# A change to a kernel

A Trainium2 kernel in raw Bass. Each change is traced through the code before it is run; then its result is given, and at the end why.

## The inputs

From the reference program:

~~~python
kernel_name = 'mk_adj_preln_d2_adj_r2_1d5219'
_drawn_inputs = setup_inputs
def setup_inputs(seed: int=0):
    np.random.seed(seed)
    _w = jnp.asarray
    def _rec_inputs():
        import jax
        import jax.numpy as jnp
        _gk = jax.random.key(seed)
        x = -0.0002928 + 1 * jax.random.normal(jax.random.fold_in(_gk, 1), (2048, 256), jnp.float32)
        _a = jax.random.bernoulli(jax.random.fold_in(_gk, 2), 0.0078125, (2048, 2048))
        _a = jnp.logical_or(_a, jnp.swapaxes(_a, -1, -2))
        _a = jnp.logical_or(_a, jnp.eye(2048, dtype=bool))
        _af = _a.astype(jnp.float32)
        _af = _af * jax.random.uniform(jax.random.fold_in(_gk, 3), (2048, 2048), jnp.float32, 0.05, 1000000000.0)
        adj = _af
        return (x, adj)
    x, adj = _rec_inputs()
    def _L0_gnn_setup():
        import jax, jax.numpy as jnp
        import numpy as np
        N_HEADS = 4
        N_HIDDEN = 256
        SLOPE = 0.01
        NEG = -1000000000.0
        key = jax.random.key(seed)
        k1, k2, k3, k4 = jax.random.split(key, 4)
        N, F_IN = (4096, 256)
        h = jax.random.normal(k1, (N, F_IN), dtype=jnp.float32)
        W = jax.random.normal(k2, (F_IN, N_HIDDEN * N_HEADS), dtype=jnp.float32) * 0.05
        a = jax.random.normal(k3, (N_HEADS, 2 * N_HIDDEN, 1), dtype=jnp.float32) * 0.05
        adj_mat = jnp.where(jax.random.uniform(k4, (N, N)) < 0.01, 0.0, NEG).astype(jnp.float32)
        return {'h': h, 'adj_mat': adj_mat, 'W': W, 'a': a}
    _L0_gnn_all = _L0_gnn_setup()
    _L0_gnn_in = {k: v for k, v in _L0_gnn_all.items() if k in ('W', 'a')}
    del _L0_gnn_all
    def _L1_gnn_setup():
        import jax, jax.numpy as jnp
        import numpy as np
        N = 4096
        F_IN = 256
        F_OUT = 256
        DENSITY = 0.01
        key = jax.random.key(seed)
        k_x, k_adj, k_w, k_b = jax.random.split(key, 4)
        input_features = jax.random.normal(k_x, (N, F_IN), dtype=jnp.float32)
        adj = (jax.random.uniform(k_adj, (N, N)) < DENSITY).astype(jnp.float32)
        idx = jnp.arange(N)
        adj = adj.at[idx, idx].set(1.0)
        W = jax.random.normal(k_w, (F_IN, F_OUT), dtype=jnp.float32) / np.sqrt(F_IN)
        b = jax.random.normal(k_b, (F_OUT,), dtype=jnp.float32) * 0.01
        return {'input_features': input_features, 'adj': adj, 'W': W, 'b': b}
    _L1_gnn_all = _L1_gnn_setup()
    _L1_gnn_in = {k: v for k, v in _L1_gnn_all.items() if k in ('W', 'b')}
    del _L1_gnn_all
    return {'x': x, 'adj': adj, 'L0_gnn_W': _L0_gnn_in['W'], 'L0_gnn_a': _L0_gnn_in['a'], 'L1_gnn_W': _L1_gnn_in['W'], 'L1_gnn_b': _L1_gnn_in['b']}
def setup_inputs(seed=0):
    import zlib
    import numpy as np
    out = dict(_drawn_inputs(seed))
    spreads = {}
    factors = {'L1_gnn_b': 6.897}
    for name, (base, spread) in spreads.items():
        noise = np.random.default_rng([zlib.crc32(name.encode()), seed]).standard_normal(out[name].shape)
        drawn = base * np.exp(spread * noise) if base else spread * noise
        out[name] = jnp.asarray(drawn.astype(out[name].dtype))
    for name, factor in factors.items():
        out[name] = (out[name] * factor).astype(out[name].dtype)
    return out
~~~

## The kernel

This version passes the check below. Parts that the changes do not touch are left out, as marked.

~~~python
from contextlib import ExitStack
import concourse.bass as bass
from concourse import mybir
P = 128
N = 2048
F = 256
HEADS = 4
NB = N // P
FK = F // P
UNITS = NB * HEADS
CH = N // 2
CB = CH // P
SLOPE = 0.01
EPS = 1e-5
# ... lines 15 to 25 stand in the diff
    with ctx:
        where = {"": (nc.sbuf_base + 63) // 64 * 64}
        def size(shape, dt):
# ... lines 29 to 35 stand in the diff
            where[""] = at + (size(shape, dt) + 31) // 32 * 32
            assert where[""] <= nc.sbuf_usable_end, name
            return nc.alloc_sbuf_tensor_at(name, shape, dt, offset=at)
        def alias(name, shape, dt, over, skip=0):
            return nc.alloc_sbuf_tensor_at(name, shape, dt, offset=where[over] + skip)
        D = place("dst_rows", [P, HEADS, N], fp32)
        AT = place("mask_t", [P, NB, N], u8)
        H = place("h_split", [P, NB, 2 * F], f32r)
        W = place("w0_split", [P, FK, HEADS, 2 * F], f32r)
# ... lines 45 to 50 stand in the diff
        UT = place("u_t", [P, 2, F], f32r)
        W1 = place("w1", [P, FK, F], fp32)
        B1 = place("b1_rows", [P, F], fp32)
        XR = place("x_res", [P, F], fp32)
        XS = place("x_sum", [P, F], fp32)
        X1 = place("x1", [P, F], fp32)
        HN1 = place("x1_norm", [P, F], fp32)
# ... lines 58 to 63 stand in the diff
        rinv = place("row_inv", [P, HEADS], fp32)
        stat = place("stat", [P, 6], fp32)
        mv = place("mean_var", [P, 2], fp32)
        veps = place("var_eps", [P, 1], fp32)
        rstd = place("rstd", [P, 1], fp32)
        power = place("power", [P, NB], fp32)
        deg = place("deg", [P, NB], fp32)
        rdeg = place("rdeg", [P, NB], fp32)
        XA = alias("x_all", [P, NB, F], fp32, "logits")
        WR = alias("w0_raw", [P, FK, HEADS, F], fp32, "adj_dst")
# ... lines 74 to 96 stand in the diff
        def sem(name):
            return ctx.enter_context(nc.semaphore(name))
        x_in = [sem(f"x_in{g}") for g in range(4)]
        w0_in, a0_in, w1_in, b1_in = sem("w0_in"), sem("a0_in"), sem("w1_in"), sem("b1_in")
# ... lines 101 to 113 stand in the diff
        probs_ready = sem("probs_ready")
        rinv_ready = sem("rinv_ready")
        chunk_transposed = sem("chunk_transposed")
        hi_ready, lo_ready = sem("hi_ready"), sem("lo_ready")
        chunk_multiplied = sem("chunk_multiplied")
# ... lines 119 to 125 stand in the diff
        norm1_ready, h1_transposed, h1_ready, hid_summed, hid_ready = (
            sem("norm1_ready"), sem("h1_transposed"), sem("h1_ready"), sem("hid_summed"),
            sem("hid_ready"))
        hid_hi_ready, hid_lo_ready = sem("hid_hi_ready"), sem("hid_lo_ready")
# ... lines 130 to 137 stand in the diff
            for ib in range(first):
# ... lines 139 to 142 left out
        def final(ib):
            return isinstance(ib, int) and ib == NB - 1
        block = ctx.enter_context(nc.Block())
        @block.sync
        def _(sp):
            for g in range(4):
                sp.dma_start(XA[:, 4 * g:4 * g + 4, :], blocks(x)[:, 4 * g:4 * g + 4, :]).then_inc(x_in[g], 16)
            sp.dma_start(AB[:, :, :].rearrange("p h d -> p (h d)"), a0.rearrange("h d o -> (h d o)").partition_broadcast(P)).then_inc(a0_in, 16)
            sp.dma_start(WR[:, :, :, :], w0.rearrange("(k p) (h d) -> p k h d", p=P, h=HEADS)).then_inc(w0_in, 16)
# ... lines 152 to 167 stand in the diff
                if not isinstance(ib, int) or ib >= 1:
# ... lines 169 to 184 stand in the diff
                    store(2 * pair + j, j)
            for j in range(2):
                sp.wait_ge(out_stored[j], 8 * NB)
        @block.gpsimd
        def _(pool):
            nc.gpsimd.memset(ident[:, :], 0.0).then_inc(zeroed, 1)
            nc.gpsimd.memset(power[:, :], -0.5).then_inc(power_ready, 1)
# ... lines 192 to 211 stand in the diff
                pool.wait_ge(veps_ready, b + 1)
# ... lines 213 to 253 stand in the diff
                                     bias=src[:, bass.ds(u, 1)]).then_inc(relu_ready, 1)
            def exp(u, h):
                act.wait_ge(logits_ready, u + 1)
                if not isinstance(u, int) or u >= HEADS:
                    act.wait_ge(rinv_ready, u - HEADS + 1)
                nc.scalar.activation(E[:, h % 2, :], E[:, h % 2, :], ACT.Exp, scale=-1.0,
                                     bias=nmax[:, h:h + 1], accum_out=rsum[:, h:h + 1]).then_inc(probs_ready, 1)
# ... lines 261 to 265 left out
            def u_half(v, h):
                act.wait_ge(rinv_ready, v + 1)
                if not isinstance(v, int) or v >= 1:
                    act.wait_ge(u_ready, v)
                act.wait_ge(chunk_multiplied, 2 * v + 2)
                nc.scalar.activation(UH[:, :], ACC[h % 2][:, F:2 * F], ACT.Copy,
                                     scale=rinv[:, h:h + 1]).then_inc(half_ready, 1)
            def ut_high(v):
                if not isinstance(v, int) or v >= 1:
                    act.wait_ge(w_multiplied, v)
                act.wait_ge(u_transposed, v + 1)
                nc.scalar.activation(UT[:, 0, :], PM[:, 0:F], ACT.Copy).then_inc(ut_hi_ready, 1)
            def h1_relu(b):
                if not isinstance(b, int) or b >= 1:
                    act.wait_ge(hid_summed, b)
                act.wait_ge(h1_transposed, b + 1)
                nc.scalar.activation(HT1[:, :, :], PM[:, 0:F].rearrange("p (k c) -> p k c", k=FK),
                                     ACT.Relu).then_inc(h1_ready, 1)
# ... lines 284 to 299 stand in the diff
                    relu_term(u + 3, (h + 3) % 4)
# ... lines 301 to 307 left out
            def body(ib):
# ... lines 309 to 332 stand in the diff
                    act.wait_ge(out_sum_ready, ib - 1)
                act.wait_ge(out_summed, ib + 1)
                if not isinstance(ib, int):
                    act.sem_inc(passed_act, 1)
                nc.scalar.activation(OH[:, j, :], ACC[j][:, F:2 * F], ACT.Copy,
                                     scale=rdeg[:, bass.ds(ib, 1)]).then_inc(out_half_ready, 1)
# ... lines 339 to 342 left out
            with act.Fori(1, NB // 2 - 1) as pair:
                for j in range(2):
                    out_half(2 * pair + j, j)
                    cast(2 * pair + j + 2, j)
            for j in range(2):
                out_half(NB - 2 + j, j)
        @block.tensor
# ... lines 350 to 356 stand in the diff
                    for k in range(FK):
                        c = (b * FK + k) * P
# ... lines 359 to 389 stand in the diff
                    last = nc.tensor.transpose(PP[m][:, j * P:(j + 1) * P], E[:, e, c:c + P], ident[:, :])
                last.then_inc(chunk_transposed, 1)
            def multiply(k, h, c):
                n = (2 * h + c) % 4
                acc = ACC[h % 2]
# ... lines 395 to 403 left out
            def transpose_u(v):
                pe.wait_ge(u_ready, v + 1)
                for k in range(FK):
                    last = nc.tensor.transpose(PM[:, k * P:(k + 1) * P], U[:, k * P:(k + 1) * P], ident[:, :])
                last.then_inc(u_transposed, 1)
            def multiply_w(v, h):
                pe.wait_ge(ut_hi_ready, v + 1)
                for k in range(FK):
                    nc.tensor.matmul(PO[:, :], UT[:, 0, k * P:(k + 1) * P], W[:, k, h, :],
                                     start=(h == 0 and k == 0), stop=False)
                pe.wait_ge(ut_lo_ready, v + 1)
                for k in range(FK):
                    last = nc.tensor.matmul(PO[:, F:2 * F], UT[:, 1, k * P:(k + 1) * P], W[:, k, h, 0:F],
                                            start=False, stop=(h == HEADS - 1 and k == FK - 1))
                last.then_inc(w_multiplied, 1)
            def transpose_h1(b):
                pe.wait_ge(norm1_ready, b + 1)
                for k in range(FK):
                    last = nc.tensor.transpose(PM[:, k * P:(k + 1) * P], HN1[:, k * P:(k + 1) * P], ident[:, :])
                last.then_inc(h1_transposed, 1)
            def hidden(b):
                pe.wait_ge(h1_ready, b + 1)
                for k in range(FK):
                    last = nc.tensor.matmul(PM[:, 0:F], HT1[:, k, :], W1[:, k, :],
                                            start=(k == 0), stop=(k == FK - 1))
                last.then_inc(hid_summed, 1)
            def slot(ib, h):
                u = 4 * ib + h
                m0, m1 = chunk_buffers(h)
                if has(u + 1):
                    pe.wait_ge(probs_ready, u + 2)
                    pe.wait_ge(lo_ready, 2 * u + 2 if h in (0, 3) else 2 * u + 1)
                    transpose_chunk((u + 1, 0), (h + 1) % 2, m0)
# ... lines 437 to 450 stand in the diff
                    elif h == 3:
                        pe.wait_ge(mask_ready, 2 * ib + 3)
                    else:
                        pe.wait_ge(lo_ready, 2 * u + 2)
                    transpose_chunk((u + 1, 1), (h + 1) % 2, m1)
# ... lines 456 to 480 stand in the diff
            def body(ib):
# ... lines 482 to 510 stand in the diff
        @block.vector
        def _(vec):
            chain = [0]
            def link(ins):
# ... lines 515 to 568 stand in the diff
                    vec.sem_inc(passed_vec, 1)
                nc.vector.tensor_tensor_reduce(out=E[:, h % 2, :], in0=E[:, h % 2, :], in1=B[:, h % 2, :],
                                               scale=-1.0, scalar=3.0e38, op0=ALU.add, op1=ALU.min,
                                               accum_out=nmax[:, h:h + 1]).then_inc(logits_ready, 1)
# ... lines 573 to 579 left out
            def u_sum(v, h):
                if not isinstance(v, int) or v >= 1:
                    vec.wait_ge(u_transposed, v)
                vec.wait_ge(half_ready, v + 1)
                nc.vector.scalar_tensor_tensor(U[:, :], ACC[h % 2][:, 0:F], rinv[:, h:h + 1], UH[:, :],
                                               ALU.mult, ALU.add).then_inc(u_ready, 1)
            def ut_low(v):
# ... lines 587 to 596 stand in the diff
                if not isinstance(b, int) or b >= 1:
                    vec.wait_ge(x1_stored, 16 * b)
                nc.vector.tensor_tensor(XS[:, :], PO[:, F:2 * F], XR[:, :], ALU.add).then_inc(x_sum_ready, 1)
                vec.wait_ge(x_sum_ready, b + 1)
                nc.vector.tensor_tensor(X1[:, :], PO[:, 0:F], XS[:, :], ALU.add).then_inc(x1_ready, 1)
# ... lines 602 to 608 left out
                nc.vector.tensor_scalar(veps[:, :], mv[:, 1:2], EPS, None, ALU.add).then_inc(veps_ready, 1)
            def norm1(b):
                vec.wait_ge(rstd_ready, b + 1)
                if not isinstance(b, int) or b >= 1:
                    vec.wait_ge(h1_transposed, b)
# ... lines 614 to 638 stand in the diff
                    low(2 * u + 3, (2 * h + 3) % 4, m1)
# ... lines 640 to 645 stand in the diff
            low(0, 0, 1)
            low(1, 1, 0)
            mask(0, 1, 1)
            def body(ib):
# ... lines 650 to 660 stand in the diff
                vec.wait_ge(deg_ready, ib + 1)
# ... lines 662 to 676 stand in the diff
                if not isinstance(ib, int) or ib >= 2:
# ... lines 678 to 715 left out
~~~

## The check

Each version is built for the chip and then run in the instruction-level simulator with its race detector on. The run must end, and the outputs must be finite and agree with the reference within bounds. A version can fail by a data race, a semaphore race, a deadlock, NaN or inf, wrong values, a read of memory that it has not written, or a refusal by the build. The simulator fills memory that was never written with NaN and refuses most reads of bytes that still belong to an earlier tile.

## Change 1, to the kernel above

~~~diff
--- before.py
+++ after.py
@@ -15,11 +15,13 @@
 def gnn_kernel(nc, x, adj, w0, a0, w1, b1, out):
     fp32 = mybir.dt.float32
     f32r = mybir.dt.float32r
+    bf16 = mybir.dt.bfloat16
     u8 = mybir.dt.uint8
     ALU = mybir.AluOpType
     ACT = mybir.ActivationFunctionType
     x1_dram = nc.dram_tensor("x1_scratch", (N, F), fp32, kind="Internal").ap()
     hid_dram = nc.dram_tensor("hidden_scratch", (N, F), fp32, kind="Internal").ap()
+    dst_dram = nc.dram_tensor("dst_scratch", (HEADS, NB, P), fp32, kind="Internal").ap()
     def blocks(t):
         return t.rearrange("(b p) f -> p b f", p=P)
     ctx = ExitStack()
@@ -29,7 +31,7 @@
             n = 1
             for s in shape[1:]:
                 n *= s
-            return n * {fp32: 4, f32r: 4, u8: 1}[dt]
+            return n * {fp32: 4, f32r: 4, bf16: 2, u8: 1}[dt]
         def place(name, shape, dt):
             at = where[""]
             where[name] = at
@@ -45,6 +47,7 @@
         E = place("logits", [P, 2, N], fp32)
         B = place("adj_dst", [P, 2, N], fp32)
         ADJ = place("adj_rows", [P, N], fp32)
+        MR = place("mask_rows", [P, N], bf16)
         PT = place("probs_t", [P, 4, 2, CH], f32r)
         U = place("u_rows", [P, F], fp32)
         UH = place("u_half", [P, F], fp32)
@@ -58,6 +61,7 @@
         HT1 = place("h1_t", [P, FK, P], fp32)
         HID = place("hidden", [P, F], fp32)
         ident = place("ident", [P, P], fp32)
+        ident_b = place("ident_b", [P, P], bf16)
         src = place("src_bias", [P, UNITS], fp32)
         nmax = place("neg_max", [P, HEADS], fp32)
         rsum = place("row_sum", [P, HEADS], fp32)
@@ -74,23 +78,32 @@
         AB = alias("a_rows", [P, HEADS, 2 * F], fp32, "adj_dst", 4 * N)
         HT = alias("h_t", [P, FK, N], fp32, "probs_t")
         o = 4 * FK * N
-        WDB = alias("wa_dst_cols", [P, FK, HEADS, P], fp32, "probs_t", o)
-        o += 4 * FK * HEADS * P
         WA = alias("wa", [P, FK, 2, HEADS], fp32, "probs_t", o)
         o += 4 * FK * 2 * HEADS
         JUNK = alias("junk", [P, F], fp32, "probs_t", o)
         o += 4 * F
         ST = alias("x_stats", [P, NB, 6], fp32, "probs_t", o)
         o += 4 * NB * 6
-        LN = alias("ln_terms", [P, 8, NB], fp32, "probs_t", o)
-        HIN = alias("hidden_in", [P, NB, F], fp32, "logits")
-        X1R = alias("x1_in", [P, NB, F], fp32, "adj_dst")
+        MV = alias("x_mean_var", [P, NB, 2], fp32, "probs_t", o)
+        o += 4 * NB * 2
+        VE = alias("x_var_eps", [P, NB], fp32, "probs_t", o)
+        o += 4 * NB
+        RS = alias("x_rstd", [P, NB], fp32, "probs_t", o)
+        o += 4 * NB
+        MB = alias("x_bias", [P, NB], fp32, "probs_t", o)
+        o += 4 * NB
+        DC = alias("dst_cols", [P, HEADS, NB], fp32, "probs_t", o)
+        o += 4 * NB * HEADS
+        DR = alias("dst_block_rows", [NB * HEADS, P], fp32, "probs_t", o)
+        HIN = alias("hidden_in", [P, NB, F], fp32, "adj_dst")
+        X1R = alias("x1_in", [P, NB, F], fp32, "logits")
         OH = alias("out_half", [P, 2, F], fp32, "adj_rows")
         OS = alias("out_sum", [P, 2, F], fp32, "adj_rows", 8 * F)
         OUT = alias("out_rows", [P, 2, F], fp32, "adj_rows", 16 * F)
         def psum(name, cols):
             return ctx.enter_context(nc.psum_tensor(name, [P, cols], fp32))
         PP = [psum(f"ps_chunk{i}", CH) for i in range(2)]
+        PB = [t[:, 0:CH // 2].bitcast(bf16) for t in PP]
         ACC = [psum(f"ps_acc{i}", 2 * F) for i in range(2)]
         PO = psum("ps_out", 2 * F)
         PM = psum("ps_misc", 2 * F)
@@ -101,13 +114,17 @@
         adj_in, xres_in = sem("adj_in"), sem("xres_in")
         x1_stored, hid_stored = sem("x1_stored"), sem("hid_stored")
         hid_in, x1_in, out_stored = sem("hid_in"), sem("x1_in"), [sem("out_stored0"), sem("out_stored1")]
+        dst_stored, dst_in = sem("dst_stored"), [sem(f"dst_in{h}") for h in range(HEADS)]
         zeroed, ident_ready, power_ready = sem("zeroed"), sem("ident_ready"), sem("power_ready")
+        ident_b_ready = sem("ident_b_ready")
         vec_step = sem("vec_step")
-        stats_ready, x_rstd_ready = sem("stats_ready"), sem("x_rstd_ready")
-        norm_ready, h_hi_ready, h_lo_ready = sem("norm_ready"), sem("h_hi_ready"), sem("h_lo_ready")
+        x_var_ready, x_rstd_ready, x_bias_ready = sem("x_var_ready"), sem("x_rstd_ready"), sem("x_bias_ready")
+        h_ready, h_hi_ready, h_lo_ready = sem("h_ready"), sem("h_hi_ready"), sem("h_lo_ready")
         h_transposed, ht_ready = sem("h_transposed"), sem("ht_ready")
-        wa_ready, wdb_ready, w_hi_ready, w_lo_ready = sem("wa_ready"), sem("wdb_ready"), sem("w_hi_ready"), sem("w_lo_ready")
-        src_summed, src_ready, d_summed, d_ready = sem("src_summed"), sem("src_ready"), sem("d_summed"), sem("d_ready")
+        wa_ready, w_hi_ready, w_lo_ready = sem("wa_ready"), sem("w_hi_ready"), sem("w_lo_ready")
+        sd_summed, src_ready, dst_cols_ready = sem("sd_summed"), sem("src_ready"), sem("dst_cols_ready")
+        dst_transposed, dst_rows_ready = sem("dst_transposed"), sem("dst_rows_ready")
+        adj_dst0_ready = sem("adj_dst0_ready")
         adj_dst_ready = sem("adj_dst_ready")
         relu_ready = sem("relu_ready")
         logits_ready = sem("logits_ready")
@@ -119,7 +136,8 @@
         half_ready, u_ready = sem("half_ready"), sem("u_ready")
         u_transposed, ut_hi_ready, ut_lo_ready = sem("u_transposed"), sem("ut_hi_ready"), sem("ut_lo_ready")
         w_multiplied = sem("w_multiplied")
-        adj_transposed, mask_ready = sem("adj_transposed"), sem("mask_ready")
+        mask_rows_ready = sem("mask_rows_ready")
+        mask_transposed, mask_ready = sem("mask_transposed"), sem("mask_ready")
         x_sum_ready, x1_ready, stat_ready, mv_ready, veps_ready, rstd_ready = (
             sem("x_sum_ready"), sem("x1_ready"), sem("stat_ready"), sem("mv_ready"),
             sem("veps_ready"), sem("rstd_ready"))
@@ -130,8 +148,11 @@
         cast_ready, out_summed, out_half_ready = sem("cast_ready"), sem("out_summed"), sem("out_half_ready")
         deg_ready, rdeg_ready, out_sum_ready, out_ready = (
             sem("deg_ready"), sem("rdeg_ready"), sem("out_sum_ready"), sem("out_ready"))
-        passed_vec, passed_act, passed_pool = sem("passed_vec"), sem("passed_act"), sem("passed_pool")
-        HSPLIT = [(0, 5), (5, 10), (10, 15)]
+        passed_vec, passed_act, passed_pool, passed_sp = (
+            sem("passed_vec"), sem("passed_act"), sem("passed_pool"), sem("passed_sp"))
+        HALF = NB // 2
+        BACK = NB - 2
+        HSPLIT = [(0, HALF), (HALF, BACK)]
         def has(u):
             return not isinstance(u, int) or 0 <= u < UNITS
         def block_loop(eng, body, first=2):
@@ -152,16 +173,29 @@
             sp.dma_start(ADJ[:, :], adj[0:P, :]).then_inc(adj_in, 16)
             sp.dma_start(W1[:, :, :], w1.rearrange("(k p) f -> p k f", p=P)).then_inc(w1_in, 16)
             sp.dma_start(B1[:, :], b1.partition_broadcast(P)).then_inc(b1_in, 16)
+            sp.wait_ge(dst_rows_ready, 1)
+            for h in range(HEADS):
+                sp.dma_start(dst_dram[h, :, :], DR[h * NB:(h + 1) * NB, :]).then_inc(dst_stored, 16)
+            sp.wait_ge(dst_stored, 16 * HEADS)
+            for h in range(HEADS):
+                sp.dma_start(D[:, h, :], dst_dram[h, :, :].rearrange("b p -> (b p)").partition_broadcast(P))\
+                    .then_inc(dst_in[h], 16)
+            def passed(b):
+                if not isinstance(b, int):
+                    sp.sem_inc(passed_sp, 1)
             def store_hidden(b):
                 sp.wait_ge(hid_ready, b + 1)
+                passed(b)
                 sp.dma_start(hid_dram[bass.ds(b * P, P), :], HID[:, :]).then_inc(hid_stored, 16)
             def store_x1(b):
                 sp.wait_ge(x1_ready, b + 1)
+                passed(b)
                 sp.dma_start(x1_dram[bass.ds(b * P, P), :], X1[:, :]).then_inc(x1_stored, 16)
             def body(ib):
                 if not final(ib):
-                    sp.wait_ge(adj_dst_ready, 4 * ib + 4)
-                    sp.wait_ge(adj_transposed, 2 * ib + 2)
+                    sp.wait_ge(adj_dst_ready, 4 * ib + 3)
+                    sp.wait_ge(mask_rows_ready, ib + 1)
+                    passed(ib)
                     sp.dma_start(ADJ[:, :], adj[bass.ds((ib + 1) * P, P), :]).then_inc(adj_in, 16)
                 if not isinstance(ib, int) or ib >= 2:
                     store_hidden(ib - 2)
@@ -169,16 +203,16 @@
                     store_x1(ib - 1)
                 sp.dma_start(XR[:, :], x[bass.ds(ib * P, P), :]).then_inc(xres_in, 16)
             block_loop(sp, body)
-            store_hidden(NB - 2)
+            sp.wait_ge(hid_stored, 16 * BACK)
+            sp.wait_ge(logits_ready, UNITS)
+            sp.dma_start(HIN[:, 0:BACK, :], blocks(hid_dram)[:, 0:BACK, :]).then_inc(hid_in, 16)
             store_x1(NB - 1)
-            sp.wait_ge(hid_stored, 16 * (NB - 1))
+            sp.wait_ge(x1_stored, 16 * NB)
             sp.wait_ge(chunk_transposed, 2 * UNITS)
-            sp.dma_start(HIN[:, 0:NB - 1, :], blocks(hid_dram)[:, 0:NB - 1, :]).then_inc(hid_in, 16)
-            sp.wait_ge(x1_stored, 16 * NB)
-            sp.wait_ge(logits_ready, UNITS)
             sp.dma_start(X1R[:, :, :], blocks(x1_dram)).then_inc(x1_in, 16)
             def store(ib, j):
                 sp.wait_ge(out_ready, ib + 1)
+                passed(ib)
                 sp.dma_start(out[bass.ds(ib * P, P), :], OUT[:, j, :]).then_inc(out_stored[j], 16)
             with sp.Fori(0, NB // 2) as pair:
                 for j in range(2):
@@ -192,20 +226,23 @@
             pool.wait_ge(zeroed, 1)
             nc.gpsimd.affine_select(out=ident[:, :], in_=ident[:, :], compare_op=ALU.not_equal, fill=1.0,
                                     base=0, pattern=[[-1, P]], channel_multiplier=1).then_inc(ident_ready, 1)
+            nc.gpsimd.tensor_copy(ident_b[:, :], ident[:, :]).then_inc(ident_b_ready, 1)
             pool.wait_ge(power_ready, 1)
-            pool.wait_ge(stats_ready, 1)
-            nc.gpsimd.tensor_tensor(LN[:, 7, :], LN[:, 6, :], power[:, :], ALU.pow).then_inc(x_rstd_ready, 1)
+            for g in range(4):
+                c = slice(4 * g, 4 * g + 4)
+                pool.wait_ge(x_var_ready, g + 1)
+                nc.gpsimd.tensor_tensor(RS[:, c], VE[:, c], power[:, c], ALU.pow).then_inc(x_rstd_ready, 1)
             def adj_dst(ib, h):
                 u = 4 * ib + h
                 if h == 0:
                     pool.wait_ge(adj_in, 16 * (ib + 1))
                 if isinstance(u, int) and u < HEADS:
-                    pool.wait_ge(d_ready, 2 * h + 2)
+                    pool.wait_ge(dst_in[h], 16)
                 if not isinstance(u, int) or u >= 2:
                     pool.wait_ge(logits_ready, u - 1)
                     pool.sem_inc(passed_pool, 1)
-                elif u == 0:
-                    pool.wait_ge(w_lo_ready, 1)
+                elif u == 1:
+                    pool.wait_ge(adj_in, 16)
                     pool.wait_ge(wa_ready, 1)
                 nc.gpsimd.tensor_tensor(B[:, h % 2, :], ADJ[:, :], D[:, h, :], ALU.add).then_inc(adj_dst_ready, 1)
             def rstd_of(b):
@@ -213,41 +250,48 @@
                 pool.sem_inc(passed_pool, 1)
                 nc.gpsimd.tensor_tensor(rstd[:, :], veps[:, :], power[:, 0:1], ALU.pow).then_inc(rstd_ready, 1)
             def body(ib):
-                adj_dst(ib, 0)
-                if not isinstance(ib, int) or ib >= 2:
-                    rstd_of(ib - 2)
-                for h in range(1, HEADS):
-                    adj_dst(ib, h)
+                for h in range(HEADS):
+                    if not isinstance(ib, int) or ib + h >= 1:
+                        adj_dst(ib, h)
+                    if h == 1 and (not isinstance(ib, int) or ib >= 2):
+                        rstd_of(ib - 2)
             block_loop(pool, body)
             rstd_of(NB - 2)
             rstd_of(NB - 1)
         @block.scalar
         def _(act):
             for g in range(4):
-                act.wait_ge(norm_ready, 4 * g + 4)
-                nc.scalar.activation(H[:, 4 * g:4 * g + 4, 0:F], XA[:, 4 * g:4 * g + 4, :],
-                                     ACT.Relu).then_inc(h_hi_ready, 1)
+                act.wait_ge(x_bias_ready, g + 1)
+                for b in range(4 * g, 4 * g + 4):
+                    last = nc.scalar.activation(XA[:, b, :], XA[:, b, :], ACT.Relu, scale=RS[:, b:b + 1],
+                                                bias=MB[:, b:b + 1])
+                last.then_inc(h_ready, 1)
             for g in range(4):
                 act.wait_ge(h_transposed, g + 1)
                 nc.scalar.activation(
                     HT[:, :, 4 * g * P:(4 * g + 4) * P].rearrange("p k (b c) -> p b k c", b=4),
                     PP[g % 2][:, :].rearrange("p (b k c) -> p b k c", b=4, k=FK),
-                    ACT.Relu).then_inc(ht_ready, 1)
-            act.wait_ge(src_summed, 1)
-            nc.scalar.activation(src[:, :], PM[:, 0:UNITS], ACT.Copy, scale=-(1.0 - SLOPE)).then_inc(src_ready, 1)
-            for n in range(2 * HEADS):
-                act.wait_ge(d_summed, n + 1)
-                nc.scalar.activation(D[:, n // 2, (n % 2) * CH:(n % 2 + 1) * CH], PP[n % 2][:, :],
-                                     ACT.Copy).then_inc(d_ready, 1)
+                    ACT.Copy).then_inc(ht_ready, 1)
+            for g in range(4):
+                nc.scalar.activation(H[:, 4 * g:4 * g + 4, 0:F], XA[:, 4 * g:4 * g + 4, :],
+                                     ACT.Copy).then_inc(h_hi_ready, 1)
+            act.wait_ge(sd_summed, 1)
+            sd = PM[:, 0:NB * 2 * HEADS].rearrange("p (b s h) -> p b s h", s=2, h=HEADS)
+            nc.scalar.activation(DC[:, :, :].rearrange("p h b -> p b h"), sd[:, :, 1, :], ACT.Copy).then_inc(dst_cols_ready, 1)
+            nc.scalar.activation(src[:, :].rearrange("p (b h) -> p b h", h=HEADS), sd[:, :, 0, :], ACT.Copy,
+                                 scale=-(1.0 - SLOPE)).then_inc(src_ready, 1)
+            act.wait_ge(dst_transposed, 1)
+            nc.scalar.activation(DR[:, :], ACC[0][0:NB * HEADS, 0:P], ACT.Copy).then_inc(dst_rows_ready, 1)
             def relu_term(u, h):
                 if isinstance(u, int) and u < 2:
                     if u == 0:
                         act.wait_ge(src_ready, 1)
+                        act.wait_ge(h_hi_ready, 4)
                         act.wait_ge(h_lo_ready, 4)
                 else:
                     act.wait_ge(chunk_transposed, 2 * u - 2)
                 if isinstance(u, int) and u < HEADS:
-                    act.wait_ge(d_ready, 2 * u + 2)
+                    act.wait_ge(dst_in[u], 16)
                 if not isinstance(u, int):
                     act.sem_inc(passed_act, 1)
                 nc.scalar.activation(E[:, h % 2, :], D[:, h, :], ACT.Relu, scale=-(1.0 - SLOPE),
@@ -284,16 +328,16 @@
             def slot(ib, h):
                 u = 4 * ib + h
                 m0, m1 = chunk_buffers(h)
-                if h == 3 and (not isinstance(ib, int) or ib >= 1):
-                    h1_relu(ib - 1)
+                if has(u - 2):
+                    ut_high(u - 2)
                 if has(u + 1):
                     high(2 * u + 2, (2 * h + 2) % 4, m0)
-                if has(u - 1):
-                    u_half(u - 1, (h - 1) % 4)
                 if has(u + 2):
                     exp(u + 2, (h + 2) % 4)
                 if has(u - 1):
-                    ut_high(u - 1)
+                    u_half(u - 1, (h - 1) % 4)
+                if h == 3 and (not isinstance(ib, int) or ib >= 1):
+                    h1_relu(ib - 1)
                 if has(u + 1):
                     high(2 * u + 3, (2 * h + 3) % 4, m1)
                 if has(u + 3):
@@ -309,24 +353,32 @@
                 for h in range(HEADS):
                     slot(ib, h)
             block_loop(act, body)
-            u_half(UNITS - 1, 3)
-            ut_high(UNITS - 1)
             def cast(ib, j):
                 if not isinstance(ib, int) or ib >= 2:
                     act.wait_ge(out_summed, ib - 1)
                     act.sem_inc(passed_act, 1)
+                elif isinstance(ib, int):
+                    act.wait_ge(chunk_multiplied, 2 * UNITS - 3 + ib)
                 nc.scalar.activation(PT[:, j, :, :].rearrange("p t (b c) -> p (t b) c", c=P),
                                      AT[:, :, bass.ds(ib * P, P)], ACT.Copy).then_inc(cast_ready, 1)
+            def hidden_high(lo, hi, rows):
+                nc.scalar.activation(H[:, lo:hi, 0:F], rows, ACT.Copy).then_inc(hid_hi_ready, 1)
             act.wait_ge(mask_ready, 2 * NB)
+            cast(0, 0)
+            ut_high(UNITS - 2)
+            act.wait_ge(hid_in, 16)
+            act.wait_ge(chunk_multiplied, 2 * UNITS - 1)
+            hidden_high(*HSPLIT[0], HIN[:, 0:HALF, :])
+            u_half(UNITS - 1, 3)
             act.wait_ge(chunk_multiplied, 2 * UNITS)
-            cast(0, 0)
-            act.wait_ge(hid_in, 16)
-            for lo, hi in HSPLIT:
-                nc.scalar.activation(H[:, lo:hi, 0:F], HIN[:, lo:hi, :], ACT.Copy).then_inc(hid_hi_ready, 1)
+            hidden_high(*HSPLIT[1], HIN[:, HALF:BACK, :])
+            ut_high(UNITS - 1)
             cast(1, 1)
+            act.wait_ge(hid_ready, NB - 1)
+            hidden_high(NB - 2, NB - 1, HID[:, :])
             h1_relu(NB - 1)
             act.wait_ge(hid_ready, NB)
-            nc.scalar.activation(H[:, NB - 1, 0:F], HID[:, :], ACT.Copy).then_inc(hid_hi_ready, 1)
+            hidden_high(NB - 1, NB, HID[:, :])
             def out_half(ib, j):
                 act.wait_ge(rdeg_ready, ib + 1)
                 if not isinstance(ib, int) or ib >= 2:
@@ -350,7 +402,7 @@
         def _(pe):
             pe.wait_ge(ident_ready, 1)
             for g in range(4):
-                pe.wait_ge(norm_ready, 4 * g + 4)
+                pe.wait_ge(h_ready, g + 1)
                 if g >= 2:
                     pe.wait_ge(ht_ready, g - 1)
                 for b in range(4):
@@ -359,31 +411,25 @@
                         last = nc.tensor.transpose(PP[g % 2][:, c:c + P], XA[:, 4 * g + b, k * P:(k + 1) * P],
                                                    ident[:, :])
                 last.then_inc(h_transposed, 1)
-            pe.wait_ge(ht_ready, 4)
             pe.wait_ge(wa_ready, 1)
             for b in range(NB):
+                if b % 4 == 0:
+                    pe.wait_ge(ht_ready, b // 4 + 1)
                 for k in range(FK):
-                    last = nc.tensor.matmul(PM[:, 4 * b:4 * b + 4], HT[:, k, b * P:(b + 1) * P], WA[:, k, 0, :],
+                    c = b * 2 * HEADS
+                    last = nc.tensor.matmul(PM[:, c:c + 2 * HEADS], HT[:, k, b * P:(b + 1) * P], WA[:, k, :, :],
                                             start=(k == 0), stop=(k == FK - 1))
-            last.then_inc(src_summed, 1)
-            pe.wait_ge(wdb_ready, 1)
-            for n in range(2 * HEADS):
-                h, c = n // 2, (n % 2) * CH
-                if n >= 2:
-                    pe.wait_ge(d_ready, n - 1)
-                for q in range(2):
-                    for k in range(FK):
-                        last = nc.tensor.matmul(PP[n % 2][:, q * 512:(q + 1) * 512], WDB[:, k, h, :],
-                                                HT[:, k, c + q * 512:c + (q + 1) * 512],
-                                                start=(k == 0), stop=(k == FK - 1))
-                last.then_inc(d_summed, 1)
-            def adj_chunk(ib, a, m):
+            last.then_inc(sd_summed, 1)
+            pe.wait_ge(dst_cols_ready, 1)
+            nc.tensor.transpose(ACC[0][0:NB * HEADS, 0:P], DC[:, :, :].rearrange("p h b -> p (h b)"),
+                                ident[:, :]).then_inc(dst_transposed, 1)
+            def mask_chunk(ib, a, m):
                 if a == 0:
-                    pe.wait_ge(adj_in, 16 * (ib + 1))
+                    pe.wait_ge(mask_rows_ready, ib + 1)
                 for j in range(CB):
                     c = a * CH + j * P
-                    last = nc.tensor.transpose(PP[m][:, j * P:(j + 1) * P], ADJ[:, c:c + P], ident[:, :])
-                last.then_inc(adj_transposed, 1)
+                    last = nc.tensor.transpose(PB[m][:, j * P:(j + 1) * P], MR[:, c:c + P], ident_b[:, :])
+                last.then_inc(mask_transposed, 1)
             def transpose_chunk(k, e, m):
                 for j in range(CB):
                     c = (k[1]) * CH + j * P
@@ -437,14 +483,14 @@
                 if not isinstance(u, int) or u >= 2:
                     pe.wait_ge(u_ready, u - 1)
                 multiply(2 * u, h, 0)
-                if has(u - 1):
-                    if h == 0 and (not isinstance(ib, int) or ib >= 2):
-                        pe.wait_ge(hid_ready, ib - 1)
-                    elif h == 3 and (not isinstance(ib, int) or ib >= 1):
-                        pe.wait_ge(h1_ready, ib)
-                    elif not isinstance(u, int) or u > 1:
-                        pe.wait_ge(ut_lo_ready, u - 1)
-                    transpose_u(u - 1)
+                if has(u - 2):
+                    if h == 2 and (not isinstance(ib, int) or ib >= 1):
+                        pe.wait_ge(x1_ready, ib)
+                    multiply_w(u - 2, (h - 2) % 4)
+                if h == 3 and (not isinstance(ib, int) or ib >= 1):
+                    transpose_h1(ib - 1)
+                if h == 0 and (not isinstance(ib, int) or ib >= 2):
+                    hidden(ib - 2)
                 if has(u + 1):
                     if h == 0:
                         pe.wait_ge(mask_ready, 2 * ib + 2)
@@ -456,25 +502,21 @@
                 multiply(2 * u + 1, h, 1)
                 if h >= 2 and not final(ib):
                     pe.wait_ge(lo_ready, 2 * u + 3)
-                    adj_chunk(ib + 1, h - 2, h - 2)
+                    mask_chunk(ib + 1, h - 2, h - 2)
                 if has(u - 1):
-                    if h == 1 and (not isinstance(ib, int) or ib >= 1):
-                        pe.wait_ge(x1_ready, ib)
-                    multiply_w(u - 1, (h - 1) % 4)
-                if not isinstance(ib, int) or ib >= 1:
-                    if h == 2:
-                        transpose_h1(ib - 1)
-                    if h == 3:
-                        hidden(ib - 1)
-            pe.wait_ge(d_ready, 2 * HEADS - 1)
-            adj_chunk(0, 0, 0)
-            pe.wait_ge(d_ready, 2 * HEADS)
+                    if h == 3 and (not isinstance(ib, int) or ib >= 1):
+                        pe.wait_ge(h1_ready, ib)
+                    if h == 0 and (not isinstance(ib, int) or ib >= 2):
+                        pe.wait_ge(hid_ready, ib - 1)
+                    transpose_u(u - 1)
+            pe.wait_ge(ident_b_ready, 1)
+            mask_chunk(0, 0, 0)
             pe.wait_ge(probs_ready, 1)
             transpose_chunk((0, 0), 0, 1)
             pe.wait_ge(mask_ready, 1)
             transpose_chunk((0, 1), 0, 0)
             pe.wait_ge(lo_ready, 1)
-            adj_chunk(0, 1, 1)
+            mask_chunk(0, 1, 1)
             pe.wait_ge(w_lo_ready, 1)
             pe.wait_ge(h_lo_ready, 4)
             pe.wait_ge(w1_in, 16)
@@ -482,29 +524,33 @@
                 for h in range(HEADS):
                     slot(ib, h)
             block_loop(pe, body)
+            def aggregate(ib, j, lo=0, hi=NB):
+                if lo == 0:
+                    pe.wait_ge(cast_ready, ib + 1)
+                    if not isinstance(ib, int) or ib >= 2:
+                        pe.wait_ge(out_sum_ready, ib - 1)
+                mask_cols = PT[:, j, :, :].rearrange("p t (b c) -> p (t b) c", c=P)
+                for b in range(lo, hi):
+                    last = nc.tensor.matmul(ACC[j][:, :], mask_cols[:, b, :], H[:, b, :],
+                                            start=(b == 0), stop=(b == NB - 1))
+                if hi == NB:
+                    last.then_inc(out_summed, 1)
+            multiply_w(UNITS - 2, 2)
+            hidden(NB - 2)
             pe.wait_ge(hid_ready, NB - 1)
             transpose_u(UNITS - 1)
+            pe.wait_ge(hid_lo_ready, 1)
+            aggregate(0, 0, 0, HALF)
             multiply_w(UNITS - 1, 3)
+            pe.wait_ge(hid_lo_ready, 2)
+            aggregate(0, 0, HALF, BACK)
             transpose_h1(NB - 1)
+            aggregate(1, 1, 0, HALF)
             hidden(NB - 1)
-            def aggregate(ib, j):
-                pe.wait_ge(cast_ready, ib + 1)
-                if not isinstance(ib, int) or ib >= 2:
-                    pe.wait_ge(out_sum_ready, ib - 1)
-                stat_t = PT[:, j, :, :].rearrange("p t (b c) -> p (t b) c", c=P)
-                for b in range(NB):
-                    if isinstance(ib, int) and ib == 0:
-                        for n, (lo, _) in enumerate(HSPLIT):
-                            if b == lo:
-                                pe.wait_ge(hid_lo_ready, n + 1)
-                        if b == NB - 1:
-                            pe.wait_ge(hid_lo_ready, len(HSPLIT) + 1)
-                    last = nc.tensor.matmul(ACC[j][:, :], stat_t[:, b, :], H[:, b, :],
-                                            start=(b == 0), stop=(b == NB - 1))
-                last.then_inc(out_summed, 1)
-            pe.wait_ge(u_ready, UNITS)
-            aggregate(0, 0)
-            aggregate(1, 1)
+            aggregate(1, 1, HALF, BACK)
+            pe.wait_ge(hid_lo_ready, 4)
+            aggregate(0, 0, BACK, NB)
+            aggregate(1, 1, BACK, NB)
             with pe.Fori(1, NB // 2) as pair:
                 for j in range(2):
                     aggregate(2 * pair + j, j)
@@ -515,54 +561,55 @@
                 chain[0] += 1
                 ins.then_inc(vec_step, 1)
                 vec.wait_ge(vec_step, chain[0])
-            for b in range(NB):
-                if b % 4 == 0:
-                    vec.wait_ge(x_in[b // 4], 16)
-                last = nc.vector.bn_stats(ST[:, b, :], XA[:, b, :])
-            link(last)
-            me, qe, mo, qo = (ST[:, :, i] for i in (1, 2, 4, 5))
-            nc.vector.tensor_tensor(LN[:, 0, :], me, mo, ALU.add)
-            nc.vector.tensor_tensor(LN[:, 2, :], qe, qo, ALU.add)
-            link(nc.vector.tensor_tensor(LN[:, 1, :], me, mo, ALU.subtract))
-            nc.vector.tensor_tensor(LN[:, 3, :], LN[:, 1, :], LN[:, 1, :], ALU.mult)
-            nc.vector.tensor_scalar(LN[:, 5, :], LN[:, 0, :], 0.5, None, ALU.mult)
-            link(nc.vector.tensor_scalar(LN[:, 4, :], LN[:, 2, :], 1.0 / F, EPS, ALU.mult, ALU.add))
-            nc.vector.scalar_tensor_tensor(LN[:, 6, :], LN[:, 3, :], 0.25, LN[:, 4, :], ALU.mult,
-                                           ALU.add).then_inc(stats_ready, 1)
+            for g in range(4):
+                c = slice(4 * g, 4 * g + 4)
+                vec.wait_ge(x_in[g], 16)
+                for b in range(4 * g, 4 * g + 4):
+                    last = nc.vector.bn_stats(ST[:, b, :], XA[:, b, :])
+                link(last)
+                for b in range(4 * g, 4 * g + 4):
+                    last = nc.vector.bn_aggr(MV[:, b, :], ST[:, b, :])
+                link(last)
+                nc.vector.tensor_scalar(VE[:, c], MV[:, c, 1], EPS, None, ALU.add).then_inc(x_var_ready, 1)
+            for g in range(4):
+                c = slice(4 * g, 4 * g + 4)
+                vec.wait_ge(x_rstd_ready, g + 1)
+                nc.vector.scalar_tensor_tensor(MB[:, c], MV[:, c, 0], -1.0, RS[:, c], ALU.mult, ALU.mult)\
+                    .then_inc(x_bias_ready, 1)
             vec.wait_ge(w0_in, 16)
             vec.wait_ge(a0_in, 16)
             for k in range(FK):
                 for s in range(2):
                     for h in range(HEADS):
-                        if k or s or h:
-                            vec.wait_ge(vec_step, chain[0])
-                        ins = nc.vector.tensor_tensor_reduce(
+                        link(nc.vector.tensor_tensor_reduce(
                             out=JUNK[:, :], in0=WR[:, k, h, :], in1=AB[:, h, s * F:(s + 1) * F], scale=1.0,
-                            scalar=0.0, op0=ALU.mult, op1=ALU.add, accum_out=WA[:, k, s, h:h + 1])
-                        chain[0] += 1
-                        ins.then_inc(vec_step, 1)
-            vec.wait_ge(vec_step, chain[0])
+                            scalar=0.0, op0=ALU.mult, op1=ALU.add, accum_out=WA[:, k, s, h:h + 1]))
             vec.sem_inc(wa_ready, 1)
-            vec.wait_ge(x_rstd_ready, 1)
-            for b in range(NB):
-                nc.vector.tensor_scalar(XA[:, b, :], XA[:, b, :], LN[:, 5, b:b + 1], LN[:, 7, b:b + 1],
-                                        ALU.subtract, ALU.mult).then_inc(norm_ready, 1)
-            for k in range(FK):
-                last = nc.vector.tensor_copy(WDB[:, k, :, :], WA[:, k, 1, :].unsqueeze(2).to_broadcast([P, HEADS, P]))
-            last.then_inc(wdb_ready, 1)
             for g in range(4):
                 vec.wait_ge(h_hi_ready, g + 1)
-                nc.vector.scalar_tensor_tensor(H[:, 4 * g:4 * g + 4, F:2 * F], XA[:, 4 * g:4 * g + 4, :], 0.0,
-                                               H[:, 4 * g:4 * g + 4, 0:F], ALU.max, ALU.subtract).then_inc(h_lo_ready, 1)
+                nc.vector.tensor_tensor(H[:, 4 * g:4 * g + 4, F:2 * F], XA[:, 4 * g:4 * g + 4, :],
+                                        H[:, 4 * g:4 * g + 4, 0:F], ALU.subtract).then_inc(h_lo_ready, 1)
             for k in range(FK):
                 link(nc.vector.tensor_scalar(W[:, k, :, 0:F], WR[:, k, :, :], 1.0 / HEADS, None, ALU.mult))
                 last = nc.vector.scalar_tensor_tensor(W[:, k, :, F:2 * F], WR[:, k, :, :], 1.0 / HEADS,
                                                       W[:, k, :, 0:F], ALU.mult, ALU.subtract)
             last.then_inc(w_lo_ready, 1)
             vec.wait_ge(b1_in, 16)
+            def mask_rows(ib):
+                vec.wait_ge(adj_in, 16 * (ib + 1))
+                if not isinstance(ib, int) or ib >= 1:
+                    vec.wait_ge(mask_transposed, 2 * ib)
+                nc.vector.tensor_scalar(MR[:, :], ADJ[:, :], 0.0, None, ALU.not_equal).then_inc(mask_rows_ready, 1)
+            mask_rows(0)
+            vec.wait_ge(w_lo_ready, 1)
+            vec.wait_ge(dst_in[0], 16)
+            nc.vector.tensor_tensor(B[:, 0, :], ADJ[:, :], D[:, 0, :], ALU.add).then_inc(adj_dst0_ready, 1)
             def logits(u, h):
                 vec.wait_ge(relu_ready, u + 1)
-                vec.wait_ge(adj_dst_ready, u + 1)
+                if isinstance(u, int) and u == 0:
+                    vec.wait_ge(adj_dst0_ready, 1)
+                else:
+                    vec.wait_ge(adj_dst_ready, u)
                 if not isinstance(u, int) or u >= HEADS:
                     vec.wait_ge(probs_ready, u - HEADS + 1)
                 if not isinstance(u, int):
@@ -587,10 +634,10 @@
                 vec.wait_ge(ut_hi_ready, v + 1)
                 nc.vector.tensor_tensor(UT[:, 1, :], PM[:, 0:F], UT[:, 0, :], ALU.subtract).then_inc(ut_lo_ready, 1)
             def mask(ib, a, m):
-                vec.wait_ge(adj_transposed, 2 * ib + a + 1)
+                vec.wait_ge(mask_transposed, 2 * ib + a + 1)
                 nc.vector.tensor_scalar(AT[:, a * CB:(a + 1) * CB, bass.ds(ib * P, P)],
-                                        PP[m][:, :].rearrange("p (b c) -> p b c", c=P), 0.0, None,
-                                        ALU.not_equal).then_inc(mask_ready, 1)
+                                        PB[m].rearrange("p (b c) -> p b c", c=P), 1.0, None,
+                                        ALU.mult).then_inc(mask_ready, 1)
             def x1_block(b):
                 vec.wait_ge(xres_in, 16 * (b + 1))
                 vec.wait_ge(w_multiplied, 4 * b + 4)
@@ -614,25 +661,27 @@
                 nc.vector.tensor_scalar(HN1[:, :], X1[:, :], mv[:, 0:1], rstd[:, 0:1], ALU.subtract, ALU.mult)\
                     .then_inc(norm1_ready, 1)
             def hidden(b):
-                if not isinstance(b, int) or b >= 1:
+                if isinstance(b, int) and b == NB - 1:
+                    vec.wait_ge(hid_lo_ready, 3)
+                elif not isinstance(b, int) or b >= 1:
                     vec.wait_ge(hid_stored, 16 * b)
                 vec.wait_ge(hid_summed, b + 1)
                 nc.vector.tensor_tensor(HID[:, :], PM[:, 0:F], B1[:, :], ALU.add).then_inc(hid_ready, 1)
             def slot(ib, h):
                 u = 4 * ib + h
                 m0, m1 = chunk_buffers(h)
-                if h == 0 and (not isinstance(ib, int) or ib >= 2):
-                    hidden(ib - 2)
+                if has(u - 2):
+                    ut_low(u - 2)
                 if has(u + 2):
                     logits(u + 2, (h + 2) % 4)
                 if has(u + 1):
                     low(2 * u + 2, (2 * h + 2) % 4, m0)
+                if h == 1 and not final(ib):
+                    mask_rows(ib + 1)
                 if has(u - 1):
                     u_sum(u - 1, (h - 1) % 4)
-                if h == 1 and (not isinstance(ib, int) or ib >= 1):
-                    x1_block(ib - 1)
-                if has(u - 1):
-                    ut_low(u - 1)
+                if h == 0 and (not isinstance(ib, int) or ib >= 2):
+                    hidden(ib - 2)
                 if h == 2 and (not isinstance(ib, int) or ib >= 1):
                     norm1(ib - 1)
                 if has(u + 1):
@@ -640,6 +689,8 @@
                 row_inverse(u, h)
                 if h >= 2 and not final(ib):
                     mask(ib + 1, h - 2, h - 2)
+                if h == 1 and (not isinstance(ib, int) or ib >= 1):
+                    x1_block(ib - 1)
             logits(0, 0)
             mask(0, 0, 0)
             logits(1, 1)
@@ -650,11 +701,6 @@
                 for h in range(HEADS):
                     slot(ib, h)
             block_loop(vec, body, first=3)
-            hidden(NB - 2)
-            u_sum(UNITS - 1, 3)
-            ut_low(UNITS - 1)
-            x1_block(NB - 1)
-            norm1(NB - 1)
             def degree(ib):
                 nc.vector.tensor_reduce(deg[:, bass.ds(ib, 1)], AT[:, bass.ds(ib, 1), :], mybir.AxisListType.XY,
                                         ALU.add).then_inc(deg_ready, 1)
@@ -662,15 +708,22 @@
                 if not isinstance(ib, int):
                     vec.sem_inc(passed_vec, 1)
                 nc.vector.reciprocal(rdeg[:, bass.ds(ib, 1)], deg[:, bass.ds(ib, 1)]).then_inc(rdeg_ready, 1)
+            def hidden_low(n, lo, hi, rows):
+                vec.wait_ge(hid_hi_ready, n)
+                nc.vector.tensor_tensor(H[:, lo:hi, F:2 * F], rows, H[:, lo:hi, 0:F],
+                                        ALU.subtract).then_inc(hid_lo_ready, 1)
+            ut_low(UNITS - 2)
+            hidden(NB - 2)
             vec.wait_ge(hid_in, 16)
-            for n, (lo, hi) in enumerate(HSPLIT):
-                vec.wait_ge(hid_hi_ready, n + 1)
-                nc.vector.tensor_tensor(H[:, lo:hi, F:2 * F], HIN[:, lo:hi, :], H[:, lo:hi, 0:F],
-                                        ALU.subtract).then_inc(hid_lo_ready, 1)
+            hidden_low(1, *HSPLIT[0], HIN[:, 0:HALF, :])
+            u_sum(UNITS - 1, 3)
+            ut_low(UNITS - 1)
+            hidden_low(2, *HSPLIT[1], HIN[:, HALF:BACK, :])
+            x1_block(NB - 1)
+            norm1(NB - 1)
+            hidden_low(3, NB - 2, NB - 1, HID[:, :])
             hidden(NB - 1)
-            vec.wait_ge(hid_hi_ready, len(HSPLIT) + 1)
-            nc.vector.tensor_tensor(H[:, NB - 1, F:2 * F], HID[:, :], H[:, NB - 1, 0:F],
-                                    ALU.subtract).then_inc(hid_lo_ready, 1)
+            hidden_low(4, NB - 1, NB, HID[:, :])
             degree(0)
             vec.wait_ge(x1_in, 16)
             def finish(ib, j):
~~~

### Trace

1. The diff, in order.
- Setup: bf16, `dst_dram`, `mask_rows` (4096 B), `ident_b` (256 B). The `probs_t` overlays are re-cut, HIN and X1R swap places, and PB is a bf16 view of 2048 B of each PP.
- Semaphores: `dst_stored`, `dst_in[h]`, `ident_b_ready`, `x_var_ready`, `x_bias_ready`, `h_ready`, `sd_summed`, `dst_*`, `adj_dst0_ready`, `mask_rows_ready`, `mask_transposed`, `passed_sp`.
- sync: dst goes through DRAM; the ADJ refill waits and tail loads change.
- gpsimd: `ident_b` copy, rstd by group, `adj_dst` from u=1, `rstd_of` after h=1.
- scalar: LayerNorm and Relu in place in XA, DC/src/DR, reordered slots, new tail.
- tensor: 8-column sd matmul, dst transpose into ACC[0], bf16 mask transposes, `multiply_w(u-2)`, split aggregates.
- vector: stats by group, `mask_rows`, B[:,0] for u=0, reordered slots and tail.

2. Space. Large buffers: 4×32768 + 3×16384 + 8192 + 4096 = 192512 B. The rest (U, UH, UT, W1, the five rows, HT1, HID, idents, smalls) is 14752 B, giving 207264 B. Usable is about 212992 B per the Trainium skill's SBUF page, less the base, which is not printed. Overlays on `probs_t`: 16384+64+1024+384+128+64+64+64+256+512 = 18944 of 32768 B. These fit, given a small base.

3. `ident_b` on gpsimd. The lines are `nc.gpsimd.affine_select(out=ident[:, :], ...).then_inc(ident_ready, 1)` and then `nc.gpsimd.tensor_copy(ident_b[:, :], ident[:, :]).then_inc(ident_b_ready, 1)`. Does anything make the copy wait for the select to finish? No `pool.wait_ge(ident_ready, 1)` stands between them; the next wait, `power_ready`, comes after the copy. `ident_ready` is waited on only by PE.
The Trainium skill's GPSIMD page says that completion of an instruction does not hold back the next Pool instruction, and that what waits on its semaphore is gated. Its stale case is a read of partitions another core wrote. Here each core would read its own 16 partitions, so silicon may well be right. The code around it still orders such pairs explicitly: `pool.wait_ge(zeroed, 1)` stands between memset and the in-place select on the same partitions, and `power_ready` between the power memset and its Pool reader. The read of `ident` by the copy is a read-after-write with no semaphore edge. This stays open as a data race.

4. Are other same-engine pairs in the diff left bare?
- Vector: `link(last)` stands after bn_stats and after bn_aggr, and every WA reduction is linked. B[:,0] over WR is preceded by `vec.wait_ge(w_lo_ready, 1)`.
- Scalar: XA is written in place, then read for H. Between them, `act.wait_ge(h_transposed, g + 1)` for all four g implies PE saw `h_ready`, so it is ordered. E over XA waits `h_hi_ready` 4 and `h_lo_ready` 4.
Only the pair in step 3 is bare.

5. dst path. Eight columns per block, 16×8 = 128 in PM, layout (b s h), matching `sd`. DC is [P,64]; its transpose gives ACC[0][0:64,0:128], and rows h*16+b match `dst_dram[h]`. The store is fully waited (`dst_stored` 64) before the loads, and each load has its own semaphore. ACC[0] is next written only after act copied DR, through dst_in, relu_ready and probs_ready. Closed.

6. Counts in adj_dst. u=0 is done by vector; pool's u adds the u-th increment, and `logits(u)` waits `adj_dst_ready` ≥ u. The first refill waits 3 and `mask_rows_ready` 1. Pool u=2 waits logits_ready 1, which follows the vector read of ADJ. Block 7: 4·7+3 = 31 sums, u=1..31. For u=1, `wa_ready` guards the AB bytes. Closed.

7. bf16 mask. PB is 1024 bf16 in one bank of PP[m], eight transposes of 128 even contiguous columns, so each element lands at its own address by the PSUM page. Vector may read bf16 from PSUM; the result goes to u8. MR rewriting waits `mask_transposed` 2·ib. PP[0] at `mask_chunk(0, 0, 0)` follows `ht_ready` 4 from the b loop. Closed.

8. PM and PO order. Slot u: `multiply_w(u-2)` waits ut_lo u-1, so PM is free for `transpose_h1(ib-1)` at h=3 or `hidden(ib-2)` at h=0. `transpose_u(u-1)` then waits `h1_ready` ib or `hid_ready` ib-1. PO: at h=2 the start for head 0 waits `x1_ready` ib, after `x1_block(ib-1)` in vector slot h=1. Closed.

9. Deadlock? Vector slot (ib,2) runs `norm1(ib-1)`, needing `rstd_of(ib-1)` in pool body ib+1 after `adj_dst(ib+1,1)`, which needs `logits_ready` 4ib+4. That slot has already issued logits 4ib+4, making 4ib+5. Refill for ib+1 needs adj_dst u=4ib+3, which needs logits 4ib+1, finished in slot (ib-1,3), before `mask_rows(ib+1)` in slot (ib,1). No cycle.

10. Tail. `cast(0,0)` waits 125 chunks (unit 62 chunk 0, PT 0) and `cast(1,1)` follows 128. `hidden_high` for blocks 0..7 waits 127, for 8..13 waits 128. HIN over B waits logits 64; 14 blocks are stored by the loop, matching `16 * BACK`. HID for 14 is read by act and vector before `hidden(15)`, which waits `hid_lo_ready` 3. ACC[0] is free after u_ready 63, and ACC[1] after `transpose_u(63)`. The chain act ut_high(63) → vector ut_low(63) → hidden_low 2 → PE second half resolves. Closed.

11. Weighing. Layout, counts, bank reuse and tail hold in the printed lines. The one unordered access is the gpsimd copy reading `ident` straight after `affine_select`, with no wait on `ident_ready`. It is met near the start, on every schedule. The doubt is whether the detector accepts Pool program order for same-partition work; the explicit `zeroed` wait on a like pair suggests it does not. The forecast is a data race on `ident`.

Verdict before the run: it fails with a data race (chance of passing: 27 in 100).

### Result

The version failed with a data race.

~~~text
RaceCondition: Single-core race (core 0)
READ(ident_69) without proper synchronization with prior op WRITE(ident_69) which is Pool instruction #8, but this READ is only synchronized with Pool instructions through #5.
Prior Instruction I-235 :  PL TensorScalarAffineSelect out=[dt.float32@ident_69_set:[[128, 128], [1, 128]]] in=[R[Pool_val_1065353216_236], dt.float32@ident_69_set:[[128, 128], [1, 128]]] base=0 pattern=[[-1, 128]] channel_multiplier=1 compare_op=AluOpType.not_equal fill_value=nan  update:S[ident_ready]++1
Current Instruction I-238 :  PL TensorCopy out=[dt.bfloat16@ident_b_70_set:[[128, 128], [1, 128]]] in=[dt.float32@ident_69_set:[[128, 128], [1, 128]]]  update:S[ident_b_ready]++1
~~~

## Trying a fix

Step 3 of the trace already found this fault. Pool instruction #8 is the `affine_select` that writes `ident` and increments `ident_ready`; the `tensor_copy` into `ident_b` reads it while synchronized only through #5. The repair can supply a Pool wait on `ident_ready` before that copy.

~~~diff
--- before.py
+++ after.py
@@ -227,4 +227,5 @@
             nc.gpsimd.affine_select(out=ident[:, :], in_=ident[:, :], compare_op=ALU.not_equal, fill=1.0,
                                     base=0, pattern=[[-1, P]], channel_multiplier=1).then_inc(ident_ready, 1)
+            pool.wait_ge(ident_ready, 1)
             nc.gpsimd.tensor_copy(ident_b[:, :], ident[:, :]).then_inc(ident_b_ready, 1)
             pool.wait_ge(power_ready, 1)
~~~

The wait counts the one increment that the select itself makes, so the copy is ordered after the write and no deadlock can come of it. No byte or later count changes. The remaining risk is a second fault hidden by this early one, in the reordered slots, the PM handovers or the tail. The printed waits there appear to cover each reuse, so a pass is more likely than not. Chance of passing: 77 in 100.

The patched version passed the check.

The run confirms that the Pool wait on `ident_ready` removes the reported race and that no second fault stops this version; the patched version was not run on a chip. The patch cures the fault: the select's own increment orders the copy after it. No part of the change is undone.

## Why change 1 failed

The deciding rule comes from the message: the checker does not accept Pool program order for a read after a write. `pool.wait_ge(zeroed, 1)` covers only the earlier memset. Before the change, Pool had no reader of `ident` after the select, and PE waited on `ident_ready`.

Harm on a chip is not settled. Both operands start at partition 0, so each Q7 core reads the 16 partitions it wrote itself; the Trainium skill's GPSIMD page reports stale reads where a different core wrote.

The trace in hindsight. Step 3 decided it and holds. Recounted and holding: 18944 B of overlays, 31 sums by block 7, and the waits of 125, 127 and 128 chunks. The first result settles step 11's doubt whether the detector accepts Pool program order on same-partition work: it does not. Step 3's remark that silicon may well be right stays open. The unit-to-chunk orders in steps 8 and 10 rest partly on left-out lines such as the rest of `multiply`.

To carry over. When a change adds a Pool instruction that reads what an earlier Pool instruction wrote, check that an explicit drain or a wait ordered after the write stands between them, such as a wait on the writer's own semaphore or on one raised by work that itself waited for the write; the checker does not accept queue order, even where both cover the same partitions.
